# Spectral tokenizer, two attention layers and two expert layers over a batch

A Trainium2 kernel in raw Bass, and a series of changes to it. Each change is traced through the code, then its result is given.

The kernel runs as a series of phases, among them `spectral_norm`, `layer_norm`, `neighbourhood_attention`, `decayed_attention` and `soft_experts`, and most of them open an `nc.Block` with one program per engine. Within a phase `staggered` issues each engine's stages with different leads, so that one engine works on step n while another is some steps ahead. Buffers rotate, in `spectral_norm` over four copies of each tile, and the matrix results go through PSUM. Engines are ordered by counting semaphores: `give_credits` adds 16 to a semaphore at the start, and a wait for `done(n)`, which is n + 17, passes once increment n (from zero) has arrived. A wait for `done(n - 4)` thus protects a buffer that is reused every four steps, and the credits satisfy it in the first steps.

## The inputs

The reference program's inputs, by name, type and shape:

~~~text
x: int32 [32, 512]
L0_tok_freq_bands: float32 [32]
L0_tok_w1: float32 [64, 128]
L0_tok_b1: float32 [128]
L0_tok_gamma: float32 [128]
L0_tok_beta: float32 [128]
L0_tok_w2: float32 [128, 64]
L0_tok_b2: float32 [64]
L0_attn_w_qkv: float32 [64, 192]
L0_attn_b_qkv: float32 [192]
L0_attn_w_proj: float32 [64, 64]
L0_attn_b_proj: float32 [64]
L0_ffn_router_w: float32 [8, 64]
L0_ffn_w1: float32 [8, 64, 64]
L0_ffn_b1: float32 [8, 64]
L0_ffn_w2: float32 [8, 64, 64]
L0_ffn_b2: float32 [8, 64]
L1_attn_Wqkv: float32 [64, 192]
L1_attn_bqkv: float32 [192]
L1_ffn_Wr: float32 [64, 8]
L1_ffn_br: float32 [8]
L1_ffn_W1: float32 [8, 64, 64]
L1_ffn_b1: float32 [8, 64]
L1_ffn_g1: float32 [8, 64]
L1_ffn_be1: float32 [8, 64]
L1_ffn_m1: float32 [8, 64]
L1_ffn_v1: float32 [8, 64]
L1_ffn_W2: float32 [8, 64, 64]
L1_ffn_b2: float32 [8, 64]
L1_ffn_g2: float32 [8, 64]
L1_ffn_be2: float32 [8, 64]
L1_ffn_m2: float32 [8, 64]
L1_ffn_v2: float32 [8, 64]
L1_ffn_Wo: float32 [8, 64, 64]
L1_ffn_bo: float32 [8, 64]
~~~

## The kernel

This version passes the check below. Parts that the changes do not touch are left out, as marked.

~~~python
from contextlib import ExitStack
import numpy as np
import concourse.bass as bass
from concourse import mybir
F32 = mybir.dt.float32
F32R = mybir.dt.float32r
BF16 = mybir.dt.bfloat16
I32 = mybir.dt.int32
ALU = mybir.AluOpType
ACT = mybir.ActivationFunctionType
AX = mybir.AxisListType.X
NB, T, D = 32, 512, 64
NP = NB // 2
HID = 2 * D
NF = D // 2
NE = 8
EP = NE // 2
NH, DH = 8, 8
KW, DIL = 31, 2
TG = T // DIL
QT = 32
NT = TG // QT
WIN = 64
LN_EPS = 1e-5
BN_EPS = 1e-3
NEG = -1.0e30
ALPHA = 0.99
def window_start(t):
    return min(max(t * QT - KW // 2, 0), TG - WIN)
CONST_PARTS = [("ident", 128), ("dft", 4 * 2 * NF), ("shift", T), ("center", 128), ("mean64", 128), ("mean128", 128),
               ("decay", T), ("winmask", 2 * WIN), ("headmask", NH), ("vmask", 18), ("rank", NE),
               ("pick", 2 * EP * 128)]
CONST_AT = {}
# ... lines 34 to 37 left out
CONST_COLS = _at
FIRST_CONST = CONST_AT["center"][0]
# ... lines 40 to 77 left out
def allocate(nc, ctx):
    s = Buffers()
    def sb(name, shape, dt=F32):
        return ctx.enter_context(nc.sbuf_tensor(name, shape, dt))
# ... lines 82 to 111 left out
    s.f1_wo = sb("f1_wo", [128, EP, D])
    s.f1_wdup = sb("f1_wdup", [128, EP, 2, D])
    s.f1_w = s.z[:, NP:NP + EP, :]
    s.f1_r = s.z[:, NP + EP, :]
    s.feat = sb("feat", [128, T])
    s.bn_diag = s.feat[:].rearrange("p (e n) -> p e n", e=EP)
    s.raw = sb("raw", [128, 2048])
    at = 0
    def part(*shape):
        nonlocal at
        n = int(np.prod(shape))
        at += n
        return s.raw[:, at - n:at]
# ... lines 125 to 127 left out
    s.loaded = ctx.enter_context(nc.semaphore("loaded"))
    s.bn_ready = ctx.enter_context(nc.semaphore("bn_ready"))
# ... lines 130 to 133 left out
COLS = {n: i for i, n in enumerate([
# ... lines 135 to 137 left out
def const(s, name, rows=128):
    at, n = CONST_AT[name]
    return s.const[0:rows, at:at + n]
def col(s, name, k=0):
    return s.cols[:, COLS[name] + k:COLS[name] + k + 1]
def cols4(s, name):
    return s.cols[:, COLS[name]:COLS[name] + EP]
# ... lines 145 to 181 left out
def prepare(nc, s, a):
    with ExitStack() as ctx:
        def sb(name, shape, dt=F32):
            return ctx.enter_context(nc.sbuf_tensor(name, shape, dt))
        def sem(name):
            return ctx.enter_context(nc.semaphore(name))
# ... lines 188 to 200 left out
        ps = [ctx.enter_context(nc.psum_tensor(f"prep_ps{n}", [128, 512], F32)) for n in range(5)]
# ... lines 202 to 206 left out
        SIGNAL, SIGNAL_T, POWER, SINCOS, MAG_T = 1, 11, 17, 22, 24
# ... lines 208 to 214 left out
        def _(pool):
            for t in cleared:
                nc.gpsimd.memset(t[:], 0.0).then_inc(zeroed, 1)
            pool.wait_ge(zeroed, len(cleared))
        @block.sync
        def _(sp):
            sp.dma_start(x_in[:], a["x"]).then_inc(x_loaded, 16)
            for dst, src in w1_loads[:-1]:
                sp.dma_start(dst, src).then_inc(w1_loaded, 16)
            sp.wait_ge(other_loaded, 16 * len(others))
        @block.scalar
        def _(sc):
            sc.dma_start(s.const[:, 0:FIRST_CONST], a["const"][:, 0:FIRST_CONST]).then_inc(const_loaded, 16)
            sc.wait_ge(zeroed, 1)
            for dst, src in w1_loads[-1:]:
                sc.dma_start(dst, src, allow_slow_non_contiguous=True).then_inc(w1_loaded, 16)
            for dst, src in others:
                sc.dma_start(dst, src, allow_slow_non_contiguous=True).then_inc(other_loaded, 16)
            sc.preload_act_table_set("sqrt_and_others")
            sc.wait_ge(dve, POWER)
            nc.scalar.activation(mag[:], power[:], ACT.Sqrt).then_inc(act, 1)
        @block.tensor
        def _(te):
            te.wait_ge(const_loaded, 16)
            te.wait_ge(dve, SIGNAL)
            for c in range(4):
                nc.tensor.transpose(ps[0][:, c * NB:(c + 1) * NB], signal[:, c * 128:(c + 1) * 128],
                                    const(s, "ident", NB)[:, 0:NB]).then_inc(pe, 1)
            te.wait_ge(dve, SIGNAL_T)
            dft = const(s, "dft").rearrange("p (c n) -> p c n", c=4)
            for c in range(4):
                nc.tensor.matmul(ps[1][0:NB, 0:2 * NF], signal_t[:, c, :], dft[:, c, :],
                                 start=(c == 0), stop=(c == 3)).then_inc(pe, 1)
            te.wait_ge(dve, SINCOS)
            nc.tensor.transpose(ps[2][:, 0:NB], sincos[:].rearrange("p a b -> p (a b)"),
                                const(s, "ident", NB)[:, 0:NB]).then_inc(pe, 1)
            nc.tensor.transpose(ps[3][0:NF, 0:NB], mag[:], const(s, "ident", NB)[:, 0:NB]).then_inc(pe, 1)
            te.wait_ge(dve, MAG_T)
            nc.tensor.matmul(ps[4][:, 0:NB], w1m[:], mag_t[:], start=True, stop=True).then_inc(pe, 1)
# ... lines 254 to 338 left out
BN_DIAG = 13
CREDITS = 16
def done(n):
    return n + (1 + CREDITS)
def give_credits(eng, *semaphores):
    for sem in semaphores:
        eng.sem_inc(sem, CREDITS)
def row(t, n):
    return t[:, bass.ds(n, 1), :].rearrange("p a b -> p (a b)")
# ... lines 348 to 352 left out
    def of(self, size):
        return self.turn * (self.unroll // size) + self.offset // size
def staggered(eng, count, unroll, *stages):
    most = max(lead for lead, _ in stages)
    for n in range(-most, 0):
        for lead, stage in stages:
            if n + lead >= 0:
                stage(Step(0, n + lead, unroll))
    last = max(1, -(-most // unroll))
    turns = count // unroll - last
    with eng.Fori(0, turns) as turn:
        for k in range(unroll):
            for lead, stage in stages:
                stage(Step(turn, k + lead, unroll))
    for k in range(last * unroll):
        for lead, stage in stages:
            if k + lead < last * unroll:
                stage(Step(turns, k + lead, unroll))
# ... lines 371 to 373 left out
def spectral_norm(nc, s, a):
    with ExitStack() as ctx:
        def sb(name, shape, dt=F32):
            return [ctx.enter_context(nc.sbuf_tensor(f"sn_{name}{k}", shape, dt)) for k in range(4)]
        def ps(name):
            return [ctx.enter_context(nc.psum_tensor(f"sn_{name}{k}", [128, T], F32)) for k in range(4)]
        def sem(name):
            return ctx.enter_context(nc.semaphore("sn_" + name))
        loads = later_loads(s, a)
        wh, wl = sb("wh", [128, HID], F32R), sb("wl", [128, HID], F32R)
        sq, ln, rstd = sb("sq", [128, T]), sb("ln", [128, T]), sb("rstd", [128, T])
        hid, var = ps("hid"), ps("var")
        s_wh, s_wl, s_hid, s_sq, s_var, s_ln, s_rstd, s_z = [sem(x) for x in ("wh", "wl", "hid", "sq", "var", "ln", "rstd", "z")]
        block = ctx.enter_context(nc.Block())
        @block.gpsimd
        def _(pool):
            give_credits(pool, s_wh)
            def weights(at):
                n, k = at.n, at.k
                phase = s.phase[:, bass.ds(n, 1)]
                pool.wait_ge(s_wl, done(n - 4))
                pool.wait_ge(s_hid, done(n - 4))
                nc.gpsimd.tensor_tensor(wh[k][:], s.w1s[:], phase.broadcast_to([128, HID]), ALU.mult).then_inc(s_wh, 1)
            staggered(nc.gpsimd, NB, 4, (0, weights))
            pool.wait_ge(s.loaded, 16 * len(loads))
            nc.gpsimd.tensor_scalar(s.bn_var[:, 0, :], cols4(s, "f1_v1"), BN_EPS, None, ALU.add).then_inc(s.bn_ready, 1)
            nc.gpsimd.tensor_scalar(s.bn_var[:, 1, :], cols4(s, "f1_v2"), BN_EPS, None, ALU.add).then_inc(s.bn_ready, 1)
        @block.sync
        def _(sp):
            for dst, src in loads:
                sp.dma_start(dst, src, allow_slow_non_contiguous=True).then_inc(s.loaded, 16)
        @block.tensor
        def _(te):
            give_credits(te, s_hid, s_var)
            def hidden(at):
                n, k = at.n, at.k
                te.wait_ge(s_wl, done(n))
                te.wait_ge(s_z, done(n - 4))
                nc.tensor.matmul(hid[k][:], wh[k][:], s.shift[:], start=True, stop=False)
                nc.tensor.matmul(hid[k][:], wl[k][:], s.shift[:], start=False, stop=True).then_inc(s_hid, 1)
            def variance(at):
                n, k = at.n, at.k
                te.wait_ge(s_sq, done(n))
                te.wait_ge(s_ln, done(n - 4))
                nc.tensor.matmul(var[k][:], const(s, "mean128"), sq[k][:], start=True, stop=True).then_inc(s_var, 1)
            staggered(nc.tensor, NB, 4, (2, variance), (4, hidden))
        @block.scalar
        def _(sc):
            sc.preload_act_table_set("natural_log_exp_and_others")
            give_credits(sc, s_sq, s_ln, s_rstd)
            def squares(at):
                n, k = at.n, at.k
                sc.wait_ge(s_hid, done(n))
                sc.wait_ge(s_var, done(n - 4))
                nc.scalar.activation(sq[k][:], hid[k][:], ACT.Square, bias=s.tok_bias[:, bass.ds(n, 1)]).then_inc(s_sq, 1)
            def logarithm(at):
                n, k = at.n, at.k
                sc.wait_ge(s_var, done(n))
                sc.wait_ge(s_rstd, done(n - 4))
                nc.scalar.activation(ln[k][:], var[k][:], ACT.Ln, bias=s.eps[:]).then_inc(s_ln, 1)
            def root(at):
                n, k = at.n, at.k
                sc.wait_ge(s_ln, done(n))
                sc.wait_ge(s_z, done(n - 4))
                nc.scalar.activation(rstd[k][:], ln[k][:], ACT.Exp, scale=-0.5).then_inc(s_rstd, 1)
            staggered(nc.scalar, NB, 4, (0, root), (1, logarithm), (3, squares))
            sc.wait_ge(s.bn_ready, 2)
            nc.scalar.activation(s.bn_scale, s.bn_var, ACT.Ln).then_inc(s.bn_ready, 1)
            sc.wait_ge(s.bn_ready, 3)
            nc.scalar.activation(s.bn_scale, s.bn_scale, ACT.Exp, scale=-0.5).then_inc(s.bn_ready, 1)
        @block.vector
        def _(ve):
            give_credits(ve, s_z, s_wl)
            def low(at):
                n, k = at.n, at.k
                ve.wait_ge(s_wh, done(n))
                ve.wait_ge(s_hid, done(n - 4))
                nc.vector.scalar_tensor_tensor(out=wl[k][:], in0=s.w1s[:], scalar=s.phase[:, bass.ds(n, 1)], in1=wh[k][:].bitcast(F32),
                                               op0=ALU.mult, op1=ALU.subtract).then_inc(s_wl, 1)
            def normalise(at):
                n, k = at.n, at.k
                ve.wait_ge(s_rstd, done(n))
                nc.vector.scalar_tensor_tensor(out=row(s.z, n), in0=hid[k][:], scalar=s.tok_bias[:, bass.ds(n, 1)],
                                               in1=rstd[k][:], op0=ALU.add, op1=ALU.mult).then_inc(s_z, 1)
            staggered(nc.vector, NB, 4, (4, low), (0, normalise))
def tokenizer_output(nc, s):
    with ExitStack() as ctx:
        g = [ctx.enter_context(nc.sbuf_tensor(f"to_g{k}", [128, 2, T], F32)) for k in range(4)]
        y = [ctx.enter_context(nc.psum_tensor(f"to_y{k}", [128, T], F32)) for k in range(4)]
        p_scale, p_bias = [ctx.enter_context(nc.psum_tensor("to_" + x, [128, 512], F32)) for x in ("scale", "bias")]
        s_g, s_y, s_h, s_derived, s_last, s_scaled = [ctx.enter_context(nc.semaphore("to_" + x)) for x in ("g", "y", "h", "derived", "last", "scaled")]
        block = ctx.enter_context(nc.Block())
        @block.scalar
        def _(sc):
            give_credits(sc, s_g)
            def gelu(at):
                sc.wait_ge(s_y, done(at.n - 4))
                nc.scalar.activation(g[at.k][:], s.z[:, bass.ds(at.n * 2, 2), :], ACT.Gelu, scale=col(s, "gamma"),
                                     bias=col(s, "beta")).then_inc(s_g, 1)
            staggered(nc.scalar, NP, 4, (0, gelu))
        @block.gpsimd
        def _(pool):
            n = [0]
            def step(ins):
                ins.then_inc(s_derived, 1)
                n[0] += 1
                pool.wait_ge(s_derived, n[0])
            derive_weights(nc, s, step)
        @block.tensor
        def _(te):
            give_credits(te, s_y)
            def product(at):
                te.wait_ge(s_g, done(at.n))
                te.wait_ge(s_h, done(at.n - 4))
                nc.tensor.matmul(y[at.k][0:64, :], s.tok_w2[:], g[at.k][:, 0, :], start=True, stop=True)
                nc.tensor.matmul(y[at.k][64:128, :], s.tok_w2[:], g[at.k][:, 1, :], start=True, stop=True).then_inc(s_y, 1)
            staggered(nc.tensor, NP, 4, (0, product))
            nc.tensor.matmul(p_bias[:, 0:1], s.a0_wp[:], col(s, "a0_bv"), start=True, stop=True).then_inc(s_last, 1)
            te.wait_ge(s_derived, BN_DIAG)
            nc.tensor.matmul(p_scale[:], const(s, "mean128"), s.feat[:], start=True, stop=True).then_inc(s_last, 1)
        @block.vector
        def _(ve):
            give_credits(ve, s_h)
            def bias(at):
                ve.wait_ge(s_y, done(at.n))
                nc.vector.tensor_scalar(row(s.h, at.n), y[at.k][:], col(s, "tok_b2"), None, ALU.add).then_inc(s_h, 1)
            staggered(nc.vector, NP, 4, (0, bias))
            ve.wait_ge(s_last, 1)
            nc.vector.tensor_tensor(col(s, "a0_bp"), p_bias[:, 0:1], col(s, "a0_bp"), ALU.add)
            ve.wait_ge(s_last, 2)
            w2 = s.f1_w2[:].rearrange("p a b -> p (a b)")
            nc.vector.scalar_tensor_tensor(out=w2, in0=p_scale[:], scalar=float(HID), in1=w2, op0=ALU.mult, op1=ALU.mult)
            nc.vector.memset(s.feat[:], 0.0).then_inc(s_scaled, 1)
            ve.wait_ge(s_scaled, 1)
def layer_norm(nc, s, tag, features=False):
    with ExitStack() as ctx:
        def sb(name):
            return [ctx.enter_context(nc.sbuf_tensor(f"{tag}_{name}{k}", [128, T], F32)) for k in range(4)]
        sq, ln, rstd = sb("sq"), sb("ln"), sb("rstd")
        cen, var = [[ctx.enter_context(nc.psum_tensor(f"{tag}_{x}{k}", [128, T], F32)) for k in range(4)] for x in ("cen", "var")]
        s_cen, s_sq, s_var, s_ln, s_rstd, s_z, s_feat = [ctx.enter_context(nc.semaphore(f"{tag}_s_{x}"))
# ... lines 515 to 517 left out
        def _(te):
            give_credits(te, s_cen, s_var)
            def centre(at):
                te.wait_ge(s_z, done(at.n - 4))
                nc.tensor.matmul(cen[at.k][:], const(s, "center"), row(s.h, at.n), start=True, stop=True).then_inc(s_cen, 1)
            def variance(at):
                te.wait_ge(s_sq, done(at.n))
                te.wait_ge(s_ln, done(at.n - 4))
                nc.tensor.matmul(var[at.k][:], const(s, "mean64"), sq[at.k][:], start=True, stop=True).then_inc(s_var, 1)
            staggered(nc.tensor, NP, 4, (2, variance), (4, centre))
        @block.scalar
        def _(sc):
            sc.preload_act_table_set("natural_log_exp_and_others")
            give_credits(sc, s_sq, s_ln, s_rstd)
            def squares(at):
                sc.wait_ge(s_cen, done(at.n))
                sc.wait_ge(s_var, done(at.n - 4))
                nc.scalar.activation(sq[at.k][:], cen[at.k][:], ACT.Square).then_inc(s_sq, 1)
            def logarithm(at):
                sc.wait_ge(s_var, done(at.n))
                sc.wait_ge(s_rstd, done(at.n - 4))
                nc.scalar.activation(ln[at.k][:], var[at.k][:], ACT.Ln, bias=s.eps[:]).then_inc(s_ln, 1)
            def root(at):
                sc.wait_ge(s_ln, done(at.n))
                sc.wait_ge(s_z, done(at.n - 4))
                nc.scalar.activation(rstd[at.k][:], ln[at.k][:], ACT.Exp, scale=-0.5).then_inc(s_rstd, 1)
            staggered(nc.scalar, NP, 4, (0, root), (1, logarithm), (3, squares))
        @block.vector
        def _(ve):
            give_credits(ve, s_z)
            def normalise(at):
                ve.wait_ge(s_rstd, done(at.n))
                nc.vector.tensor_tensor(row(s.z, at.n), cen[at.k][:], rstd[at.k][:], ALU.mult).then_inc(s_z, 1)
            staggered(nc.vector, NP, 4, (0, normalise))
        @block.gpsimd
        def _(pool):
            if features:
                give_credits(pool, s_feat)
                def add(at):
                    pool.wait_ge(s_z, done(at.n))
                    pool.wait_ge(s_feat, done(at.n - 1))
                    nc.gpsimd.tensor_tensor(s.feat[:], s.feat[:], row(s.z, at.n), ALU.add).then_inc(s_feat, 1)
                staggered(nc.gpsimd, NP, 4, (0, add))
def stack_high(nc, s, zs, zrow):
    return pool_copy(nc, s, zs[:], zrow.unsqueeze(1).broadcast_to([128, 2, T]))
def stack_low(nc, zs, zrow, b):
    own, other = slice(64 * b, 64 * b + 64), slice(64 - 64 * b, 128 - 64 * b)
    return nc.vector.tensor_tensor(zs[other, b, :], zrow[own, :], zs[own, b, :].bitcast(F32), ALU.subtract)
def neighbourhood_attention(nc, s):
    with ExitStack() as ctx:
        def sb(name, shape, dt=F32, n=2):
            return [ctx.enter_context(nc.sbuf_tensor(f"na_{name}{k}", shape, dt)) for k in range(n)]
        def ps(name, n=1):
            return [ctx.enter_context(nc.psum_tensor(f"na_{name}{k}", [128, 512], F32)) for k in range(n)]
        def sem(name):
            return ctx.enter_context(nc.semaphore("na_" + name))
        zt, zs = sb("zt", [128, T]), sb("zs", [128, 2, T], F32R)
        q = sb("q", [128, 2, 2, TG])
        kk = sb("k", [128, 2, TG])
        kblk = [s.z[:, NP + NH * k:NP + NH * k + NH, :].rearrange("p h (two t) -> p h two t", two=2) for k in range(2)]
        v = sb("v", [128, 2 * NT, 2, NH // 2, 18])
        diff, e = sb("diff", [128, NH * WIN]), sb("e", [128, NH * WIN])
        rowmax = sb("rowmax", [128, NH])
        et = sb("et", [128, NH // 2, 128])
        rden = sb("rden", [128, NH // 2, 2])
        on = sb("on", [128, 2, D])
        ot = sb("ot", [128, 2, TG])
        p_s, p_t, p_o, p_prep, p_out = ps("ps", 2), ps("pt", 2), ps("po", 2), ps("pprep")[0], ps("pout")[0]
        p_ot = p_out
        s_zt, s_high, s_low, s_prep, s_prepd, s_k, s_score, s_max, s_diff, s_e, s_et, s_etd, s_o, s_rden, s_on, s_ot, s_otd, s_out, s_h, s_zero = [
            sem(x) for x in ("zt", "high", "low", "prep", "prepd", "k", "score", "max", "diff", "e", "et", "etd", "o", "rden", "on", "ot", "otd", "out", "h", "zero")]
        block = ctx.enter_context(nc.Block())
        PREP = 4
        def group(at):
            g = at.k % 8
            return g // 4, g // 2 % 2, g % 2
        def product(i, part):
            return i * PREP + part
        @block.gpsimd
        def _(pool):
            give_credits(pool, s_zt, s_high)
            def copy(at):
                if at.k % 8 == 0:
                    i = at.of(8)
                    pool.wait_ge(s_prep, done(product(i - 2, PREP - 1)))
                    stack_high(nc, s, zs[at.k // 8], row(s.z, i)).then_inc(s_high, 1)
                    pool_copy(nc, s, zt[at.k // 8][:], row(s.z, i)).then_inc(s_zt, 1)
            staggered(nc.gpsimd, 8 * NP, 16, (0, copy))
        @block.tensor
        def _(te):
# ... lines 608 to 630 left out
            def scores(at):
                par, half, b = group(at)
                te.wait_ge(s_diff, done(at.n - 2))
                if at.k % 8 == 0:
                    te.wait_ge(s_k, done(at.of(8)))
                bank = p_s[at.k % 2]
                nc.tensor.matmul(bank[:, 0:NH * WIN], s.ident_b[:], s.winmask[:, half, :, :], start=True, stop=False, skip_group_check=True)
                for c in range(4):
                    t = 4 * half + c
                    w = window_start(t)
                    mm = nc.tensor.matmul(bank[QT * c:QT * c + QT, 0:NH * WIN], q[at.k // 8][:, b, par, t * QT:t * QT + QT],
                                          kblk[at.k // 8][:, :, par, w:w + WIN], start=False, stop=True, skip_group_check=True)
                mm.then_inc(s_score, 1)
# ... lines 644 to 650 left out
            def values(at):
# ... lines 652 to 654 left out
                for c in range(NH // 2):
                    for t in range(4):
                        mm = nc.tensor.matmul(p_o[at.k % 2][QT * t:QT * t + QT, c * 18:c * 18 + 18], et[at.k % 2][0:2 * WIN, c, QT * t:QT * t + QT],
                                              v[at.k // 8][0:2 * WIN, par * NT + 4 * half + t, b, c, :], start=True, stop=True)
                mm.then_inc(s_o, 1)
            def turn(at):
                if at.k % 2 == 1:
                    te.wait_ge(s_on, done(at.n))
                    te.wait_ge(s_otd, done(at.of(2) - 1))
                    if at.k % 8 == 1:
                        te.wait_ge(s_h, done(at.of(8) - 1))
                    nc.tensor.transpose(p_ot[:, 0:128], on[at.k // 2 % 2][:].rearrange("p a b -> p (a b)"), const(s, "ident")).then_inc(s_ot, 1)
            def project(at):
                if at.k % 8 == 7:
                    i = at.of(8)
                    te.wait_ge(s_otd, done(at.of(2)))
                    nc.tensor.matmul(p_out[:], s.a0_wp[:], ot[at.k // 8][:].rearrange("p a b -> p (a b)"), start=True, stop=True).then_inc(s_out, 1)
            staggered(nc.tensor, 8 * NP, 16, (6, transposes), (4, values), (1, project), (2, turn), (9, scores), (16, prepare_pair))
        @block.scalar
        def _(sc):
            sc.preload_act_table_set("natural_log_exp_and_others")
            give_credits(sc, s_e, s_etd, s_otd, s_prepd)
            sc.wait_ge(s_zero, 6)
            def fetch_prepared(at):
                if at.k % 2:
                    return
                part, i, k = at.k // 2 % PREP, at.of(8), at.k // 8
                bank = p_prep
                sc.wait_ge(s_prep, done(product(i, part)))
                if part < 2:
                    if part == 0:
                        sc.wait_ge(s_k, done(i - 2))
                        sc.wait_ge(s_score, done(i * 8 - 9))
                    own = slice(64 * part, 64 * part + 64)
                    by_parity = bank[:].rearrange("p (t two) -> p two t", two=2)
# ... lines 690 to 702 left out
            def exponential(at):
                sc.wait_ge(s_diff, done(at.n))
                sc.wait_ge(s_et, done(at.n - 2))
                nc.scalar.activation(e[at.k % 2][:], diff[at.k % 2][:], ACT.Exp, scale=float(DH) ** -0.5).then_inc(s_e, 1)
            def fetch(at):
                sc.wait_ge(s_et, done(at.n))
                sc.wait_ge(s_o, done(at.n - 2))
                nc.scalar.activation(et[at.k % 2][0:2 * WIN, :, :].rearrange("p a b -> p (a b)"), p_t[at.k % 2][0:2 * WIN, :], ACT.Copy).then_inc(s_etd, 1)
            def fetch_output(at):
                if at.k % 2 == 1:
                    par, half, _ = group(at)
                    sc.wait_ge(s_ot, done(at.of(2)))
                    if at.k % 8 == 1:
                        sc.wait_ge(s_out, done(at.of(8) - 2))
                    nc.scalar.activation(ot[at.k // 8][:, par, half * 128:half * 128 + 128], p_ot[:, 0:128], ACT.Copy).then_inc(s_otd, 1)
            staggered(nc.scalar, 8 * NP, 16, (7, exponential), (5, fetch), (1, fetch_output), (15, fetch_prepared))
        @block.vector
        def _(ve):
            give_credits(ve, s_low, s_max, s_diff, s_k, s_rden, s_on, s_h)
            for t in (*q, *v):
                nc.vector.memset(t[:], 0.0).then_inc(s_zero, 1)
            ve.wait_ge(s_zero, 4)
            for t in v:
                sums = t[:, :, :, :, 16:18].rearrange("p a b c d -> p (a b c) d")
                nc.vector.tensor_tensor(sums, sums, const(s, "vmask")[:, 16:18].unsqueeze(1).broadcast_to([128, 2 * NT * NH, 2]), ALU.add)\
                    .then_inc(s_zero, 1)
            def low(at):
                if at.k % 8 == 0:
                    i = at.of(8)
                    ve.wait_ge(s_high, done(i))
                    stack_low(nc, zs[at.k // 8], row(s.z, i), 0)
                    stack_low(nc, zs[at.k // 8], row(s.z, i), 1).then_inc(s_low, 1)
            def keys_by_head(at):
                part, i, b = at.k % 8, at.of(8), at.k // 8
                if 3 <= part < 6:
                    if part == 3:
                        ve.wait_ge(s_prepd, done(product(i, 1)))
                        ve.wait_ge(s_score, done(i * 8 - 9))
                    for h in ((0, 1), (2, 3, 4), (5, 6, 7))[part - 3]:
                        ins = nc.vector.tensor_scalar(kblk[b][:, h, :, :], kk[b][:], const(s, "headmask")[:, h:h + 1], None, ALU.mult)
                    if part == 5:
                        ins.then_inc(s_k, 1)
            def maximum(at):
                ve.wait_ge(s_score, done(at.n))
# ... lines 747 to 770 left out
def mixture_of_experts(nc, s):
    with ExitStack() as ctx:
        def sb(name, shape, dt=F32, n=2):
            return [ctx.enter_context(nc.sbuf_tensor(f"me_{name}{k}", shape, dt)) for k in range(n)]
        def ps(name, n=2):
            return [ctx.enter_context(nc.psum_tensor(f"me_{name}{k}", [128, T], F32)) for k in range(n)]
# ... lines 777 to 788 left out
        s_zr, s_rl, s_lt, s_rt, s_route, s_gap, s_tanh, s_ctin = [ctx.enter_context(nc.semaphore("me_" + x)) for x in (
            "zr", "rl", "lt", "rt", "route", "gap", "tanh", "s_ctin")]
        ROUTE = 20
        s_zero, s_high, s_low, s_hz, s_t, s_ct, s_w1, s_c, s_g, s_gw, s_w2, s_h = [
            ctx.enter_context(nc.semaphore("me_" + x)) for x in ("zero", "high", "low", "hz", "t", "ct", "w1", "c", "g", "gw", "w2", "h")]
# ... lines 794 to 807 left out
            def prepare(at):
                if at.k % 8 == 0:
                    i, k = at.of(8), at.k // 8
                    pool.wait_ge(s_w1, done(at.n - 9))
                    stack_high(nc, s, zs[k], row(s.z, i)).then_inc(s_high, 1)
                    nc.gpsimd.tensor_tensor(row(s.h, i), row(s.h, i), row(s.z, i), ALU.add).then_inc(s_hz, 1)
# ... lines 814 to 963 left out
            def low(at):
                if at.k % 8 == 0:
                    i = at.of(8)
                    ve.wait_ge(s_high, done(i))
                    stack_low(nc, zs[at.k // 8], row(s.z, i), 0)
                    stack_low(nc, zs[at.k // 8], row(s.z, i), 1).then_inc(s_low, 1)
# ... lines 970 to 981 left out
def decayed_attention(nc, s):
    with ExitStack() as ctx:
        def sb(name, shape, dt=F32, n=4):
            return [ctx.enter_context(nc.sbuf_tensor(f"da_{name}{k}", shape, dt)) for k in range(n)]
        def ps(name, n=1):
            return [ctx.enter_context(nc.psum_tensor(f"da_{name}{k}", [128, T], F32)) for k in range(n)]
# ... lines 988 to 996 left out
        s_zt, s_high, s_low, s_q, s_k, s_ql, s_kh, s_kl, s_v, s_vt, s_s, s_sm, s_o, s_h, s_qh = [
            ctx.enter_context(nc.semaphore("da_" + x)) for x in ("s_zt", "high", "low", "q", "k", "ql", "kh", "kl", "v", "s_vt", "s", "sm", "o", "h", "s_qh")]
        block = ctx.enter_context(nc.Block())
        @block.gpsimd
        def _(pool):
            give_credits(pool, s_zt, s_high)
            def prepare(at):
                i = at.of(2)
                if at.k % 2 == 0:
                    pool.wait_ge(s_v, done(i - 4))
                    pool.wait_ge(s_k, done(at.n - 7))
                    pool_copy(nc, s, zt[at.k // 2][:], row(s.z, i)).then_inc(s_zt, 1)
                    stack_high(nc, s, zs[at.k // 2], row(s.z, i)).then_inc(s_high, 1)
            staggered(nc.gpsimd, NB, 8, (0, prepare))
        @block.tensor
        def _(te):
            give_credits(te, s_q, s_k, s_v, s_s, s_o)
            def queries_keys(at):
                te.wait_ge(s_low, done(at.n))
                z = zs[at.k // 2][:, at.k % 2, :]
                te.wait_ge(s_ql, done(at.n - 1))
                nc.tensor.matmul(p_q[:], s.a1_qkh[:, 0, :], z, start=True, stop=False)
                nc.tensor.matmul(p_q[:], s.a1_qkl[:, 0, :], z, start=False, stop=True).then_inc(s_q, 1)
                te.wait_ge(s_kl, done(at.n - 1))
                nc.tensor.matmul(p_k[:], s.a1_qkh[:, 1, :], z, start=True, stop=False)
                nc.tensor.matmul(p_k[:], s.a1_qkl[:, 1, :], z, start=False, stop=True).then_inc(s_k, 1)
            def values(at):
                if at.k % 2 == 0:
                    i = at.of(2)
                    te.wait_ge(s_zt, done(i))
                    te.wait_ge(s_vt, done(i - 1))
                    for c in range(4):
                        mm = nc.tensor.matmul(p_v[:, c * 128:c * 128 + 128], zt[at.k // 2][:, c * 128:c * 128 + 128], s.a1_wv[:], start=True, stop=True)
                    mm.then_inc(s_v, 1)
            def scores(at):
                te.wait_ge(s_kl, done(at.n))
                te.wait_ge(s_sm, done(4 * at.n - 1))
                for j in range(4):
                    keys = kk[at.k % 4][:, 128 * j:128 * j + 128]
                    nc.tensor.matmul(bank[j], keys, qh[at.k % 4][:, 128 * j:], start=True, stop=False, skip_group_check=True)
                    mm = nc.tensor.matmul(bank[j], keys, ql[at.k % 4][:, 128 * j:], start=False, stop=True, skip_group_check=True)
                    if j != 2:
                        mm.then_inc(s_s, 1)
            def outputs(at):
                b = at.k % 2
                te.wait_ge(s_sm, done(4 * at.n + 3))
                if b == 0:
                    te.wait_ge(s_vt, done(at.of(2)))
                    te.wait_ge(s_h, done(at.of(2) - 2))
                for j in range(4):
                    mm = nc.tensor.matmul(p_o[at.k // 2 % 2][64 * b:64 * b + 64, 128 * j:], vt[at.k // 2][:, j, 64 * b:64 * b + 64], sm[at.k % 2][j],
                                          start=(j == 0), stop=(j == 3), skip_group_check=True)
                mm.then_inc(s_o, 1)
            staggered(nc.tensor, NB, 8, (1, outputs), (3, scores), (6, queries_keys), (6, values))
        @block.scalar
        def _(sc):
            give_credits(sc, s_qh, s_kh)
            def high(at):
                sc.wait_ge(s_q, done(at.n))
                sc.wait_ge(s_s, done(3 * at.n - 10))
                nc.scalar.activation(qh[at.k % 4][:], p_q[:], ACT.Identity, bias=col(s, "a1_bq")).then_inc(s_qh, 1)
                sc.wait_ge(s_k, done(at.n))
                nc.scalar.activation(kk[at.k % 4][:], p_k[:], ACT.Identity, bias=col(s, "a1_bk")).then_inc(s_kh, 1)
            staggered(nc.scalar, NB, 8, (5, high))
# ... lines 1061 to 1063 left out
            def low(at):
                ve.wait_ge(s_high, done(at.of(2)))
                stack_low(nc, zs[at.k // 2], row(s.z, at.of(2)), at.k % 2).then_inc(s_low, 1)
# ... lines 1067 to 1091 left out
def soft_router(nc, s):
    with ExitStack() as ctx:
        def sb(name, shape):
            return ctx.enter_context(nc.sbuf_tensor("sr_" + name, shape, F32))
# ... lines 1096 to 1098 left out
        ps = [ctx.enter_context(nc.psum_tensor(f"sr_p{k}", [128, 4, 128], F32)) for k in range(6)]
        s_p, s_v, s_a = [ctx.enter_context(nc.semaphore("sr_" + x)) for x in ("pe", "dve", "act")]
        block = ctx.enter_context(nc.Block())
        @block.tensor
        def _(te):
            for c in range(4):
                nc.tensor.matmul(ps[0][:, c, :], s.feat[:, c * 128:c * 128 + 128], s.f1_wr[:], start=True, stop=True).then_inc(s_p, 1)
            te.wait_ge(s_v, 8)
            for ep in range(EP):
                for c in range(4):
                    nc.tensor.matmul(ps[1 + ep][:, c, :], wide_w[:, c, 2 * ep:2 * ep + 2, :].rearrange("p a b -> p (a b)"), const(s, "ident"),
                                     start=True, stop=True).then_inc(s_p, 1)
            for ep in range(EP):
                te.wait_ge(s_a, ep + 2)
                nc.tensor.matmul(ps[5][:].rearrange("p a b -> p (a b)"), s.f1_wdup[:, ep, :, :].rearrange("p a b -> p (a b)"), s.f1_w[:, ep, :],
                                 start=(ep == 0), stop=(ep == EP - 1)).then_inc(s_p, 1)
        @block.scalar
        def _(sc):
            sc.preload_act_table_set("natural_log_exp_and_others")
            sc.wait_ge(s_v, 4)
            nc.scalar.activation(w[:], logits[:], ACT.Exp).then_inc(s_a, 1)
            for ep in range(EP):
                sc.wait_ge(s_p, 4 + 4 * (ep + 1))
                nc.scalar.activation(s.f1_w[:, ep, :], ps[1 + ep][:].rearrange("p a b -> p (a b)"), ACT.Copy).then_inc(s_a, 1)
            sc.wait_ge(s_p, 24)
            nc.scalar.activation(s.f1_r, ps[5][:].rearrange("p a b -> p (a b)"), ACT.Copy).then_inc(s_a, 1)
# ... lines 1125 to 1144 left out
def soft_experts(nc, s, out):
    with ExitStack() as ctx:
        def sb(name, shape, dt=F32, n=2):
            return [ctx.enter_context(nc.sbuf_tensor(f"se_{name}{k}", shape, dt)) for k in range(n)]
        def ps(name, n=2):
            return [ctx.enter_context(nc.psum_tensor(f"se_{name}{k}", [128, T], F32)) for k in range(n)]
# ... lines 1151 to 1156 left out
        s_high, s_low, s_hr, s_split, s_w1, s_a1, s_a1h, s_a1l, s_w2, s_a2, s_wo, s_res, s_t, s_rows, *s_out = [
            ctx.enter_context(nc.semaphore("se_" + x)) for x in ("high", "low", "hr", "split", "w1", "s_a1", "s_a1h", "s_a1l", "w2", "s_a2", "wo", "s_res", "t", "s_rows", "out0", "out1")]
        block = ctx.enter_context(nc.Block())
        def where(at):
            return at.k % 8 // EP, at.k % EP
        @block.gpsimd
        def _(pool):
            give_credits(pool, s_high, s_hr)
            nc.gpsimd.tensor_copy(w2h[:], s.f1_w2[:]).then_inc(s_split, 1)
            pool.wait_ge(s_split, 1)
            nc.gpsimd.tensor_tensor(w2l[:], s.f1_w2[:], w2h[:].bitcast(F32), ALU.subtract).then_inc(s_split, 1)
            def prepare(at):
                if at.k % 8 == 0:
                    i, k = at.of(8), at.k // 8
                    pool.wait_ge(s_w1, done(at.n - 9))
                    stack_high(nc, s, zs[k], row(s.z, i)).then_inc(s_high, 1)
                    nc.gpsimd.tensor_tensor(row(s.h, i), row(s.h, i), s.f1_r, ALU.add).then_inc(s_hr, 1)
            staggered(nc.gpsimd, 8 * NP, 16, (0, prepare))
        @block.tensor
        def _(te):
            give_credits(te, s_w1, s_w2, s_wo, s_t)
            te.wait_ge(s_split, 2)
            def first(at):
                b, ep = where(at)
                if at.k % 8 == 0:
                    te.wait_ge(s_low, done(at.of(8)))
                te.wait_ge(s_a1h, done(at.n - 2))
                z = zs[at.k // 8][:, b, :]
# ... lines 1185 to 1206 left out
                        mm = nc.tensor.transpose(p_t[:, c * 128:c * 128 + 128], res[at.k // 8][:, c::4], const(s, "ident"))
                    mm.then_inc(s_t, 1)
            staggered(nc.tensor, 8 * NP, 16, (8, first), (5, second), (3, third), (1, turn))
        @block.scalar
        def _(sc):
            give_credits(sc, s_a1, s_a1h, s_rows)
            def relu(at):
                _, ep = where(at)
                sc.wait_ge(s_w1, done(at.n))
                sc.wait_ge(s_a1l, done(at.n - 2))
                sc.wait_ge(s_w2, done(at.n - 4))
                scale, shift = col(s, "f1_g1", ep), col(s, "f1_be1", ep)
                nc.scalar.activation(a1[at.k % 2][:], p_1[at.k % 2][:], ACT.Relu, scale=scale, bias=shift).then_inc(s_a1, 1)
                nc.scalar.activation(a1h[at.k % 4][:], p_1[at.k % 2][:], ACT.Relu, scale=scale, bias=shift).then_inc(s_a1h, 1)
            def fetch(at):
                if at.k % 8 == 7:
                    i = at.of(8)
                    sc.wait_ge(s_t, done(i))
                    sc.wait_ge(s_out[at.k // 8], at.of(16) * 16 + 16)
                    nc.scalar.activation(rows[at.k // 8][:].rearrange("p b t c -> p t b c"), p_t[:].rearrange("p (t b c) -> p t b c", t=4, b=2),
                                         ACT.Copy).then_inc(s_rows, 1)
            staggered(nc.scalar, 8 * NP, 16, (7, relu), (0, fetch))
        @block.vector
        def _(ve):
            give_credits(ve, s_low, s_a1l, s_a2, s_res)
            def low(at):
                if at.k % 8 == 0:
                    i = at.of(8)
                    ve.wait_ge(s_high, done(i))
                    stack_low(nc, zs[at.k // 8], row(s.z, i), 0)
                    stack_low(nc, zs[at.k // 8], row(s.z, i), 1).then_inc(s_low, 1)
            def split(at):
                ve.wait_ge(s_a1, done(at.n))
                ve.wait_ge(s_a1h, done(at.n))
                ve.wait_ge(s_w2, done(at.n - 4))
                nc.vector.tensor_tensor(a1l[at.k % 4][:], a1[at.k % 2][:], a1h[at.k % 4][:].bitcast(F32), ALU.subtract).then_inc(s_a1l, 1)
            def weigh(at):
                _, ep = where(at)
                ve.wait_ge(s_w2, done(at.n))
                ve.wait_ge(s_wo, done(at.n - 4))
                nc.vector.scalar_tensor_tensor(out=a2[at.k % 4][:], in0=p_2[at.k % 2][:], scalar=col(s, "f1_be2", ep), in1=s.f1_w[:, ep, :],
                                               op0=ALU.max, op1=ALU.mult).then_inc(s_a2, 1)
            def residual(at):
                if at.k % 8 == 7:
# ... lines 1251 to 1257 left out
        def _(sp):
            for x in s_out:
                sp.sem_inc(x, 16)
            def store(at):
                sp.wait_ge(s_rows, done(at.n))
                sp.dma_start(out[bass.ds(at.n * 2, 2), :, :].rearrange("b (p t) c -> p b (t c)", t=4),
                             rows[at.k][:].rearrange("p b t c -> p b (t c)")).then_inc(s_out[at.k], 16)
            staggered(nc.sync, NP, 2, (0, store))
            for x in s_out:
                sp.wait_ge(x, 16 * (1 + NP // 2))
def build(nc, a, out):
    with ExitStack() as ctx:
        s = allocate(nc, ctx)
        prepare(nc, s, a)
        spectral_norm(nc, s, a)
        tokenizer_output(nc, s)
        layer_norm(nc, s, "ln0")
        neighbourhood_attention(nc, s)
        layer_norm(nc, s, "ln1")
        mixture_of_experts(nc, s)
        layer_norm(nc, s, "ln2")
        decayed_attention(nc, s)
        layer_norm(nc, s, "ln3", features=True)
        soft_router(nc, s)
        soft_experts(nc, s, out)
_INS = ['x', 'L0_tok_freq_bands', 'L0_tok_w1', 'L0_tok_b1', 'L0_tok_gamma', 'L0_tok_beta', 'L0_tok_w2', 'L0_tok_b2',
# ... lines 1284 to 1287 left out
def kernel(**inputs):
# ... lines 1289 to 1292 left out
    for name in _INS + ["const"]:
        array = constants() if name == "const" else np.ascontiguousarray(inputs[name])
        arrays[f"in_{name}"] = array
        aps[name] = nc.dram_tensor(f"in_{name}", array.shape, mybir.dt.from_np(array.dtype), kind="ExternalInput").ap()
    out = nc.dram_tensor("out", (NB, T, D), F32, kind="ExternalOutput").ap()
# ... lines 1298 to 1301 left out
~~~

## The check

Each version is built for the chip and then run in the instruction-level simulator with its race detector on. The run must end, and the outputs must be finite and agree with the reference within bounds. A version can fail by a data race (a PSUM bank conflict among them), a semaphore race, a deadlock, NaN or inf, wrong values, a read of memory that it has not written, or a refusal by the build. The simulator fills memory that was never written with NaN and refuses most reads of bytes that still belong to an earlier tile.

## Change 1, to the kernel above

This one passes the check and is taken as given; a later change starts from it.

~~~diff
--- before.py
+++ after.py
@@ -115,7 +115,7 @@
     s.f1_r = s.z[:, NP + EP, :]
     s.feat = sb("feat", [128, T])
     s.bn_diag = s.feat[:].rearrange("p (e n) -> p e n", e=EP)
-    s.raw = sb("raw", [128, 2048])
+    s.raw = sb("raw", [128, 2 * NE * D + 128 + 4 * D + EP * D + 2 * D + 3 * 2 * EP])
     at = 0
     def part(*shape):
         nonlocal at
@@ -505,7 +505,12 @@
             nc.vector.scalar_tensor_tensor(out=w2, in0=p_scale[:], scalar=float(HID), in1=w2, op0=ALU.mult, op1=ALU.mult)
             nc.vector.memset(s.feat[:], 0.0).then_inc(s_scaled, 1)
             ve.wait_ge(s_scaled, 1)
-def layer_norm(nc, s, tag, features=False):
+def window_buffers(nc, ctx):
+    q = [ctx.enter_context(nc.sbuf_tensor(f"na_q{k}", [128, 2, 2, TG], F32)) for k in range(2)]
+    v = [ctx.enter_context(nc.sbuf_tensor(f"na_v{k}", [128, 2 * NT, 2, NH // 2, 18], F32))
+         for k in range(2)]
+    return q, v
+def layer_norm(nc, s, tag, features=False, windows=None):
     with ExitStack() as ctx:
         def sb(name):
             return [ctx.enter_context(nc.sbuf_tensor(f"{tag}_{name}{k}", [128, T], F32)) for k in range(4)]
@@ -551,6 +556,16 @@
             staggered(nc.vector, NP, 4, (0, normalise))
         @block.gpsimd
         def _(pool):
+            if windows:
+                q, v = windows
+                for t in (*q, *v):
+                    nc.gpsimd.memset(t[:], 0.0).then_inc(s_feat, 1)
+                pool.wait_ge(s_feat, 4)
+                for t in v:
+                    sums = t[:, :, :, :, 16:18].rearrange("p a b c d -> p (a b c) d")
+                    nc.gpsimd.tensor_tensor(sums, sums, const(s, "vmask")[:, 16:18].unsqueeze(1).broadcast_to([128, 2 * NT * NH, 2]), ALU.add)\
+                        .then_inc(s_feat, 1)
+                pool.wait_ge(s_feat, 6)
             if features:
                 give_credits(pool, s_feat)
                 def add(at):
@@ -563,7 +578,7 @@
 def stack_low(nc, zs, zrow, b):
     own, other = slice(64 * b, 64 * b + 64), slice(64 - 64 * b, 128 - 64 * b)
     return nc.vector.tensor_tensor(zs[other, b, :], zrow[own, :], zs[own, b, :].bitcast(F32), ALU.subtract)
-def neighbourhood_attention(nc, s):
+def neighbourhood_attention(nc, s, q, v):
     with ExitStack() as ctx:
         def sb(name, shape, dt=F32, n=2):
             return [ctx.enter_context(nc.sbuf_tensor(f"na_{name}{k}", shape, dt)) for k in range(n)]
@@ -572,10 +587,8 @@
         def sem(name):
             return ctx.enter_context(nc.semaphore("na_" + name))
         zt, zs = sb("zt", [128, T]), sb("zs", [128, 2, T], F32R)
-        q = sb("q", [128, 2, 2, TG])
         kk = sb("k", [128, 2, TG])
         kblk = [s.z[:, NP + NH * k:NP + NH * k + NH, :].rearrange("p h (two t) -> p h two t", two=2) for k in range(2)]
-        v = sb("v", [128, 2 * NT, 2, NH // 2, 18])
         diff, e = sb("diff", [128, NH * WIN]), sb("e", [128, NH * WIN])
         rowmax = sb("rowmax", [128, NH])
         et = sb("et", [128, NH // 2, 128])
@@ -674,7 +687,6 @@
         def _(sc):
             sc.preload_act_table_set("natural_log_exp_and_others")
             give_credits(sc, s_e, s_etd, s_otd, s_prepd)
-            sc.wait_ge(s_zero, 6)
             def fetch_prepared(at):
                 if at.k % 2:
                     return
@@ -719,13 +731,6 @@
         @block.vector
         def _(ve):
             give_credits(ve, s_low, s_max, s_diff, s_k, s_rden, s_on, s_h)
-            for t in (*q, *v):
-                nc.vector.memset(t[:], 0.0).then_inc(s_zero, 1)
-            ve.wait_ge(s_zero, 4)
-            for t in v:
-                sums = t[:, :, :, :, 16:18].rearrange("p a b c d -> p (a b c) d")
-                nc.vector.tensor_tensor(sums, sums, const(s, "vmask")[:, 16:18].unsqueeze(1).broadcast_to([128, 2 * NT * NH, 2]), ALU.add)\
-                    .then_inc(s_zero, 1)
             def low(at):
                 if at.k % 8 == 0:
                     i = at.of(8)
@@ -1030,8 +1035,9 @@
                     mm.then_inc(s_v, 1)
             def scores(at):
                 te.wait_ge(s_kl, done(at.n))
-                te.wait_ge(s_sm, done(4 * at.n - 1))
                 for j in range(4):
+                    if j < 3:
+                        te.wait_ge(s_sm, done(4 * at.n + (-4, -3, -1)[j]))
                     keys = kk[at.k % 4][:, 128 * j:128 * j + 128]
                     nc.tensor.matmul(bank[j], keys, qh[at.k % 4][:, 128 * j:], start=True, stop=False, skip_group_check=True)
                     mm = nc.tensor.matmul(bank[j], keys, ql[at.k % 4][:, 128 * j:], start=False, stop=True, skip_group_check=True)
@@ -1271,8 +1277,10 @@
         prepare(nc, s, a)
         spectral_norm(nc, s, a)
         tokenizer_output(nc, s)
-        layer_norm(nc, s, "ln0")
-        neighbourhood_attention(nc, s)
+        with ExitStack() as inner:
+            q, v = window_buffers(nc, inner)
+            layer_norm(nc, s, "ln0", windows=(q, v))
+            neighbourhood_attention(nc, s, q, v)
         layer_norm(nc, s, "ln1")
         mixture_of_experts(nc, s)
         layer_norm(nc, s, "ln2")
~~~

## Change 2, to the kernel above

~~~diff
--- before.py
+++ after.py
@@ -115,7 +115,7 @@
     s.f1_r = s.z[:, NP + EP, :]
     s.feat = sb("feat", [128, T])
     s.bn_diag = s.feat[:].rearrange("p (e n) -> p e n", e=EP)
-    s.raw = sb("raw", [128, 2048])
+    s.raw = sb("raw", [128, 2 * NE * D + 128 + 4 * D + EP * D + 2 * D + 3 * 2 * EP])
     at = 0
     def part(*shape):
         nonlocal at
@@ -381,20 +381,25 @@
             return ctx.enter_context(nc.semaphore("sn_" + name))
         loads = later_loads(s, a)
         wh, wl = sb("wh", [128, HID], F32R), sb("wl", [128, HID], F32R)
-        sq, ln, rstd = sb("sq", [128, T]), sb("ln", [128, T]), sb("rstd", [128, T])
+        cen, sq, ln, rstd = [sb(x, [128, T]) for x in ("cen", "sq", "ln", "rstd")]
         hid, var = ps("hid"), ps("var")
-        s_wh, s_wl, s_hid, s_sq, s_var, s_ln, s_rstd, s_z = [sem(x) for x in ("wh", "wl", "hid", "sq", "var", "ln", "rstd", "z")]
+        s_wh, s_wl, s_hid, s_cen, s_sq, s_var, s_ln, s_rstd, s_z = [sem(x) for x in ("wh", "wl", "hid", "cen", "sq", "var", "ln", "rstd", "z")]
         block = ctx.enter_context(nc.Block())
         @block.gpsimd
         def _(pool):
-            give_credits(pool, s_wh)
+            give_credits(pool, s_wh, s_sq)
             def weights(at):
                 n, k = at.n, at.k
                 phase = s.phase[:, bass.ds(n, 1)]
                 pool.wait_ge(s_wl, done(n - 4))
                 pool.wait_ge(s_hid, done(n - 4))
                 nc.gpsimd.tensor_tensor(wh[k][:], s.w1s[:], phase.broadcast_to([128, HID]), ALU.mult).then_inc(s_wh, 1)
-            staggered(nc.gpsimd, NB, 4, (0, weights))
+            def squares(at):
+                n, k = at.n, at.k
+                pool.wait_ge(s_cen, done(n))
+                pool.wait_ge(s_var, done(n - 4))
+                nc.gpsimd.tensor_tensor(sq[k][:], cen[k][:], cen[k][:], ALU.mult).then_inc(s_sq, 1)
+            staggered(nc.gpsimd, NB, 4, (7, weights), (3, squares))
             pool.wait_ge(s.loaded, 16 * len(loads))
             nc.gpsimd.tensor_scalar(s.bn_var[:, 0, :], cols4(s, "f1_v1"), BN_EPS, None, ALU.add).then_inc(s.bn_ready, 1)
             nc.gpsimd.tensor_scalar(s.bn_var[:, 1, :], cols4(s, "f1_v2"), BN_EPS, None, ALU.add).then_inc(s.bn_ready, 1)
@@ -408,7 +413,7 @@
             def hidden(at):
                 n, k = at.n, at.k
                 te.wait_ge(s_wl, done(n))
-                te.wait_ge(s_z, done(n - 4))
+                te.wait_ge(s_cen, done(n - 4))
                 nc.tensor.matmul(hid[k][:], wh[k][:], s.shift[:], start=True, stop=False)
                 nc.tensor.matmul(hid[k][:], wl[k][:], s.shift[:], start=False, stop=True).then_inc(s_hid, 1)
             def variance(at):
@@ -416,16 +421,11 @@
                 te.wait_ge(s_sq, done(n))
                 te.wait_ge(s_ln, done(n - 4))
                 nc.tensor.matmul(var[k][:], const(s, "mean128"), sq[k][:], start=True, stop=True).then_inc(s_var, 1)
-            staggered(nc.tensor, NB, 4, (2, variance), (4, hidden))
+            staggered(nc.tensor, NB, 4, (2, variance), (5, hidden))
         @block.scalar
         def _(sc):
             sc.preload_act_table_set("natural_log_exp_and_others")
-            give_credits(sc, s_sq, s_ln, s_rstd)
-            def squares(at):
-                n, k = at.n, at.k
-                sc.wait_ge(s_hid, done(n))
-                sc.wait_ge(s_var, done(n - 4))
-                nc.scalar.activation(sq[k][:], hid[k][:], ACT.Square, bias=s.tok_bias[:, bass.ds(n, 1)]).then_inc(s_sq, 1)
+            give_credits(sc, s_ln, s_rstd)
             def logarithm(at):
                 n, k = at.n, at.k
                 sc.wait_ge(s_var, done(n))
@@ -436,14 +436,19 @@
                 sc.wait_ge(s_ln, done(n))
                 sc.wait_ge(s_z, done(n - 4))
                 nc.scalar.activation(rstd[k][:], ln[k][:], ACT.Exp, scale=-0.5).then_inc(s_rstd, 1)
-            staggered(nc.scalar, NB, 4, (0, root), (1, logarithm), (3, squares))
+            staggered(nc.scalar, NB, 4, (0, root), (1, logarithm))
             sc.wait_ge(s.bn_ready, 2)
             nc.scalar.activation(s.bn_scale, s.bn_var, ACT.Ln).then_inc(s.bn_ready, 1)
             sc.wait_ge(s.bn_ready, 3)
             nc.scalar.activation(s.bn_scale, s.bn_scale, ACT.Exp, scale=-0.5).then_inc(s.bn_ready, 1)
         @block.vector
         def _(ve):
-            give_credits(ve, s_z, s_wl)
+            give_credits(ve, s_z, s_wl, s_cen)
+            def centre(at):
+                n, k = at.n, at.k
+                ve.wait_ge(s_hid, done(n))
+                ve.wait_ge(s_sq, done(n - 4))
+                nc.vector.tensor_scalar(cen[k][:], hid[k][:], s.tok_bias[:, bass.ds(n, 1)], None, ALU.add).then_inc(s_cen, 1)
             def low(at):
                 n, k = at.n, at.k
                 ve.wait_ge(s_wh, done(n))
@@ -453,9 +458,8 @@
             def normalise(at):
                 n, k = at.n, at.k
                 ve.wait_ge(s_rstd, done(n))
-                nc.vector.scalar_tensor_tensor(out=row(s.z, n), in0=hid[k][:], scalar=s.tok_bias[:, bass.ds(n, 1)],
-                                               in1=rstd[k][:], op0=ALU.add, op1=ALU.mult).then_inc(s_z, 1)
-            staggered(nc.vector, NB, 4, (4, low), (0, normalise))
+                nc.vector.tensor_tensor(row(s.z, n), cen[k][:], rstd[k][:], ALU.mult).then_inc(s_z, 1)
+            staggered(nc.vector, NB, 4, (0, normalise), (4, centre), (6, low))
 def tokenizer_output(nc, s):
     with ExitStack() as ctx:
         g = [ctx.enter_context(nc.sbuf_tensor(f"to_g{k}", [128, 2, T], F32)) for k in range(4)]
@@ -1030,8 +1034,9 @@
                     mm.then_inc(s_v, 1)
             def scores(at):
                 te.wait_ge(s_kl, done(at.n))
-                te.wait_ge(s_sm, done(4 * at.n - 1))
                 for j in range(4):
+                    if j < 3:
+                        te.wait_ge(s_sm, done(4 * at.n + (-4, -3, -1)[j]))
                     keys = kk[at.k % 4][:, 128 * j:128 * j + 128]
                     nc.tensor.matmul(bank[j], keys, qh[at.k % 4][:, 128 * j:], start=True, stop=False, skip_group_check=True)
                     mm = nc.tensor.matmul(bank[j], keys, ql[at.k % 4][:, 128 * j:], start=False, stop=True, skip_group_check=True)
~~~

In `spectral_norm`, vector now writes `cen`, gpsimd squares it and `normalise` multiplies it by `rstd`; `s.raw` is resized, and `scores` in `decayed_attention` waits on `s_sm` per `j`. Two things are to be checked: whether `normalise` and `squares` have finished with `cen[k]` before `centre` rewrites it, and whether each `bank[j]` has been read before `scores` overwrites it.

The vector line is `staggered(nc.vector, NB, 4, (0, normalise), (4, centre), (6, low))`. Ahead of the loop it issues `centre` 0 to 3 and `low` 0 to 5. The loop opens with `normalise` 0, which reads `cen[0]`, and then `centre` 4, which writes `cen[0]` again.

`centre` 4 waits for `s_hid` at `done(4)` = 21 and `s_sq` at `done(0)` = 17. The second count covers `squares` 0. `hidden` 4 in turn waited for `low` 4 and `centre` 0, both issued before `normalise` 0. `normalise` 0 adds only to `s_z`, and the one wait left on `s_z` is in `root`, so nothing that `centre` 4 waits for covers that read. Only the order of the two on the vector queue is left, and the race detector asks for a counted wait.

The three `s_sm` waits of `scores` lie in `decayed_attention`, many phases later, so they are not reached first. The write to `cen[0]` is unordered against the read in `normalise`.

Verdict: it fails with a data race.

Result: the version failed with a data race.

~~~text
RaceCondition: Single-core race (core 0)
WRITE(sn_cen0) without proper synchronization with prior op READ(sn_cen0) which is DVE instruction #37, but this WRITE is only synchronized with DVE instructions through #34.
Prior Instruction I-629 : DVE TensorTensor out=[dt.float32@z_set:R[DVE_tmp_634][[16384, 128], [1, 512]]] in=[dt.float32@sn_cen0_set:[[512, 128], [1, 512]], dt.float32@sn_rstd0_set:[[512, 128], [1, 512]]] op=AluOpType.mult  update:S[sn_z]++1
[cut]
~~~

## Change 3, to the kernel above

This one passes the check and is taken as given; a later change starts from it.

~~~diff
--- before.py
+++ after.py
@@ -115,7 +115,7 @@
     s.f1_r = s.z[:, NP + EP, :]
     s.feat = sb("feat", [128, T])
     s.bn_diag = s.feat[:].rearrange("p (e n) -> p e n", e=EP)
-    s.raw = sb("raw", [128, 2048])
+    s.raw = sb("raw", [128, 2 * NE * D + 128 + 4 * D + EP * D + 2 * D + 3 * 2 * EP])
     at = 0
     def part(*shape):
         nonlocal at
@@ -381,20 +381,25 @@
             return ctx.enter_context(nc.semaphore("sn_" + name))
         loads = later_loads(s, a)
         wh, wl = sb("wh", [128, HID], F32R), sb("wl", [128, HID], F32R)
-        sq, ln, rstd = sb("sq", [128, T]), sb("ln", [128, T]), sb("rstd", [128, T])
+        cen, sq, ln, rstd = [sb(x, [128, T]) for x in ("cen", "sq", "ln", "rstd")]
         hid, var = ps("hid"), ps("var")
-        s_wh, s_wl, s_hid, s_sq, s_var, s_ln, s_rstd, s_z = [sem(x) for x in ("wh", "wl", "hid", "sq", "var", "ln", "rstd", "z")]
+        s_wh, s_wl, s_hid, s_cen, s_sq, s_var, s_ln, s_rstd, s_z = [sem(x) for x in ("wh", "wl", "hid", "cen", "sq", "var", "ln", "rstd", "z")]
         block = ctx.enter_context(nc.Block())
         @block.gpsimd
         def _(pool):
-            give_credits(pool, s_wh)
+            give_credits(pool, s_wh, s_sq)
             def weights(at):
                 n, k = at.n, at.k
                 phase = s.phase[:, bass.ds(n, 1)]
                 pool.wait_ge(s_wl, done(n - 4))
                 pool.wait_ge(s_hid, done(n - 4))
                 nc.gpsimd.tensor_tensor(wh[k][:], s.w1s[:], phase.broadcast_to([128, HID]), ALU.mult).then_inc(s_wh, 1)
-            staggered(nc.gpsimd, NB, 4, (0, weights))
+            def squares(at):
+                n, k = at.n, at.k
+                pool.wait_ge(s_cen, done(n))
+                pool.wait_ge(s_var, done(n - 4))
+                nc.gpsimd.tensor_tensor(sq[k][:], cen[k][:], cen[k][:], ALU.mult).then_inc(s_sq, 1)
+            staggered(nc.gpsimd, NB, 4, (7, weights), (3, squares))
             pool.wait_ge(s.loaded, 16 * len(loads))
             nc.gpsimd.tensor_scalar(s.bn_var[:, 0, :], cols4(s, "f1_v1"), BN_EPS, None, ALU.add).then_inc(s.bn_ready, 1)
             nc.gpsimd.tensor_scalar(s.bn_var[:, 1, :], cols4(s, "f1_v2"), BN_EPS, None, ALU.add).then_inc(s.bn_ready, 1)
@@ -408,7 +413,7 @@
             def hidden(at):
                 n, k = at.n, at.k
                 te.wait_ge(s_wl, done(n))
-                te.wait_ge(s_z, done(n - 4))
+                te.wait_ge(s_cen, done(n - 4))
                 nc.tensor.matmul(hid[k][:], wh[k][:], s.shift[:], start=True, stop=False)
                 nc.tensor.matmul(hid[k][:], wl[k][:], s.shift[:], start=False, stop=True).then_inc(s_hid, 1)
             def variance(at):
@@ -416,16 +421,11 @@
                 te.wait_ge(s_sq, done(n))
                 te.wait_ge(s_ln, done(n - 4))
                 nc.tensor.matmul(var[k][:], const(s, "mean128"), sq[k][:], start=True, stop=True).then_inc(s_var, 1)
-            staggered(nc.tensor, NB, 4, (2, variance), (4, hidden))
+            staggered(nc.tensor, NB, 4, (2, variance), (5, hidden))
         @block.scalar
         def _(sc):
             sc.preload_act_table_set("natural_log_exp_and_others")
-            give_credits(sc, s_sq, s_ln, s_rstd)
-            def squares(at):
-                n, k = at.n, at.k
-                sc.wait_ge(s_hid, done(n))
-                sc.wait_ge(s_var, done(n - 4))
-                nc.scalar.activation(sq[k][:], hid[k][:], ACT.Square, bias=s.tok_bias[:, bass.ds(n, 1)]).then_inc(s_sq, 1)
+            give_credits(sc, s_ln, s_rstd)
             def logarithm(at):
                 n, k = at.n, at.k
                 sc.wait_ge(s_var, done(n))
@@ -436,14 +436,20 @@
                 sc.wait_ge(s_ln, done(n))
                 sc.wait_ge(s_z, done(n - 4))
                 nc.scalar.activation(rstd[k][:], ln[k][:], ACT.Exp, scale=-0.5).then_inc(s_rstd, 1)
-            staggered(nc.scalar, NB, 4, (0, root), (1, logarithm), (3, squares))
+            staggered(nc.scalar, NB, 4, (0, root), (1, logarithm))
             sc.wait_ge(s.bn_ready, 2)
             nc.scalar.activation(s.bn_scale, s.bn_var, ACT.Ln).then_inc(s.bn_ready, 1)
             sc.wait_ge(s.bn_ready, 3)
             nc.scalar.activation(s.bn_scale, s.bn_scale, ACT.Exp, scale=-0.5).then_inc(s.bn_ready, 1)
         @block.vector
         def _(ve):
-            give_credits(ve, s_z, s_wl)
+            give_credits(ve, s_z, s_wl, s_cen)
+            def centre(at):
+                n, k = at.n, at.k
+                ve.wait_ge(s_hid, done(n))
+                ve.wait_ge(s_sq, done(n - 4))
+                ve.wait_ge(s_z, done(n - 4))
+                nc.vector.tensor_scalar(cen[k][:], hid[k][:], s.tok_bias[:, bass.ds(n, 1)], None, ALU.add).then_inc(s_cen, 1)
             def low(at):
                 n, k = at.n, at.k
                 ve.wait_ge(s_wh, done(n))
@@ -453,9 +459,8 @@
             def normalise(at):
                 n, k = at.n, at.k
                 ve.wait_ge(s_rstd, done(n))
-                nc.vector.scalar_tensor_tensor(out=row(s.z, n), in0=hid[k][:], scalar=s.tok_bias[:, bass.ds(n, 1)],
-                                               in1=rstd[k][:], op0=ALU.add, op1=ALU.mult).then_inc(s_z, 1)
-            staggered(nc.vector, NB, 4, (4, low), (0, normalise))
+                nc.vector.tensor_tensor(row(s.z, n), cen[k][:], rstd[k][:], ALU.mult).then_inc(s_z, 1)
+            staggered(nc.vector, NB, 4, (0, normalise), (4, centre), (6, low))
 def tokenizer_output(nc, s):
     with ExitStack() as ctx:
         g = [ctx.enter_context(nc.sbuf_tensor(f"to_g{k}", [128, 2, T], F32)) for k in range(4)]
@@ -1030,8 +1035,9 @@
                     mm.then_inc(s_v, 1)
             def scores(at):
                 te.wait_ge(s_kl, done(at.n))
-                te.wait_ge(s_sm, done(4 * at.n - 1))
                 for j in range(4):
+                    if j < 3:
+                        te.wait_ge(s_sm, done(4 * at.n + (-4, -3, -1)[j]))
                     keys = kk[at.k % 4][:, 128 * j:128 * j + 128]
                     nc.tensor.matmul(bank[j], keys, qh[at.k % 4][:, 128 * j:], start=True, stop=False, skip_group_check=True)
                     mm = nc.tensor.matmul(bank[j], keys, ql[at.k % 4][:, 128 * j:], start=False, stop=True, skip_group_check=True)
~~~

## Change 4, on top of change 3

~~~diff
--- before.py
+++ after.py
@@ -448,7 +448,6 @@
                 n, k = at.n, at.k
                 ve.wait_ge(s_hid, done(n))
                 ve.wait_ge(s_sq, done(n - 4))
-                ve.wait_ge(s_z, done(n - 4))
                 nc.vector.tensor_scalar(cen[k][:], hid[k][:], s.tok_bias[:, bass.ds(n, 1)], None, ALU.add).then_inc(s_cen, 1)
             def low(at):
                 n, k = at.n, at.k
@@ -460,7 +459,7 @@
                 n, k = at.n, at.k
                 ve.wait_ge(s_rstd, done(n))
                 nc.vector.tensor_tensor(row(s.z, n), cen[k][:], rstd[k][:], ALU.mult).then_inc(s_z, 1)
-            staggered(nc.vector, NB, 4, (0, normalise), (4, centre), (6, low))
+            staggered(nc.vector, NB, 4, (0, normalise), (6, low), (4, centre))
 def tokenizer_output(nc, s):
     with ExitStack() as ctx:
         g = [ctx.enter_context(nc.sbuf_tensor(f"to_g{k}", [128, 2, T], F32)) for k in range(4)]
~~~

The wait on `s_z` is removed from `centre` in `spectral_norm`, and the vector engine now issues `low` before `centre` in each step. Two things are to be checked: whether `normalise` has finished reading `cen[k]` before `centre` four steps later rewrites it, and whether `low` ahead of `centre` leaves no cycle through `s_wh`, `s_hid` and `s_cen`.

The vector line is now `staggered(nc.vector, NB, 4, (0, normalise), (6, low), (4, centre))`. The loop opens with `normalise` 0, which reads `cen[0]`, then `low` 6, then `centre` 4, which writes `cen[0]` again. `centre` 4 keeps two waits, `s_hid` at `done(4)` = 21 and `s_sq` at `done(0)` = 17.

Count 17 of `s_sq` covers the read by `squares` 0. Count 21 of `s_hid` comes from `hidden` 4, which waited for `low` 4 and `centre` 0, and both were issued ahead of `normalise` 0. `normalise` 0 adds only to `s_z`, which only `root` still waits on. `low` 6 between the two waits for `s_wh` and for `s_hid` at `done(2)`, not for `s_z`. The order on the vector queue alone is left, and for this pair the race detector asks for a counted wait.

As for a circle, `low` n+6 needs `weights` n+6 and `hidden` n+2, and `centre` n+4 needs `hidden` n+4, all issued in earlier steps, so the swap closes none. The engines run on to `centre` 4, whose write races with the read in `normalise` 0.

Verdict: it fails with a data race.

Result: the version failed with a data race.

~~~text
RaceCondition: Single-core race (core 0)
WRITE(sn_cen0) without proper synchronization with prior op READ(sn_cen0) which is DVE instruction #37, but this WRITE is only synchronized with DVE instructions through #33.
Prior Instruction I-629 : DVE TensorTensor out=[dt.float32@z_set:R[DVE_tmp_634][[16384, 128], [1, 512]]] in=[dt.float32@sn_cen0_set:[[512, 128], [1, 512]], dt.float32@sn_rstd0_set:[[512, 128], [1, 512]]] op=AluOpType.mult  update:S[sn_z]++1
[cut]
~~~

## Change 5, on top of change 1

~~~diff
--- before.py
+++ after.py
@@ -597,8 +597,8 @@
         ot = sb("ot", [128, 2, TG])
         p_s, p_t, p_o, p_prep, p_out = ps("ps", 2), ps("pt", 2), ps("po", 2), ps("pprep")[0], ps("pout")[0]
         p_ot = p_out
-        s_zt, s_high, s_low, s_prep, s_prepd, s_k, s_score, s_max, s_diff, s_e, s_et, s_etd, s_o, s_rden, s_on, s_ot, s_otd, s_out, s_h, s_zero = [
-            sem(x) for x in ("zt", "high", "low", "prep", "prepd", "k", "score", "max", "diff", "e", "et", "etd", "o", "rden", "on", "ot", "otd", "out", "h", "zero")]
+        s_zt, s_high, s_low, s_prep, s_prepd, s_k, s_score, s_max, s_diff, s_e, s_et, s_etd, s_o, s_rden, s_on, s_ot, s_otd, s_out, s_h = [
+            sem(x) for x in ("zt", "high", "low", "prep", "prepd", "k", "score", "max", "diff", "e", "et", "etd", "o", "rden", "on", "ot", "otd", "out", "h")]
         block = ctx.enter_context(nc.Block())
         PREP = 4
         def group(at):
@@ -1168,9 +1168,6 @@
         @block.gpsimd
         def _(pool):
             give_credits(pool, s_high, s_hr)
-            nc.gpsimd.tensor_copy(w2h[:], s.f1_w2[:]).then_inc(s_split, 1)
-            pool.wait_ge(s_split, 1)
-            nc.gpsimd.tensor_tensor(w2l[:], s.f1_w2[:], w2h[:].bitcast(F32), ALU.subtract).then_inc(s_split, 1)
             def prepare(at):
                 if at.k % 8 == 0:
                     i, k = at.of(8), at.k // 8
@@ -1216,6 +1213,7 @@
         @block.scalar
         def _(sc):
             give_credits(sc, s_a1, s_a1h, s_rows)
+            nc.scalar.activation(w2h[:], s.f1_w2[:], ACT.Copy).then_inc(s_split, 1)
             def relu(at):
                 _, ep = where(at)
                 sc.wait_ge(s_w1, done(at.n))
@@ -1235,6 +1233,8 @@
         @block.vector
         def _(ve):
             give_credits(ve, s_low, s_a1l, s_a2, s_res)
+            ve.wait_ge(s_split, 1)
+            nc.vector.tensor_tensor(w2l[:], s.f1_w2[:], w2h[:].bitcast(F32), ALU.subtract).then_inc(s_split, 1)
             def low(at):
                 if at.k % 8 == 0:
                     i = at.of(8)
~~~

In `soft_experts`, the split of `s.f1_w2` moves from gpsimd to a scalar `ACT.Copy` into `w2h` and a vector subtraction into `w2l`, and the `s_zero` semaphore of `neighbourhood_attention` is dropped. Two things are to be checked: whether `s_split` orders `w2h` before the subtraction and both before the matmuls, and whether the `ACT.Copy` leaves in `w2h` the high part that `w2l` completes.

`s_split` gets no credits, so it starts at 0. The scalar engine issues the `ACT.Copy` into `w2h` right after its `give_credits`, behind no wait, and adds 1. Vector stands at `ve.wait_ge(s_split, 1)`, then reads `w2h`, writes `w2l` and adds 1. The gpsimd lines that added before are gone, so the second count can come only from the subtraction, which itself follows the first. `te.wait_ge(s_split, 2)` stands ahead of the tensor engine's `staggered`, so every matmul comes after both writes.

The `ACT.Copy` has no scale or bias, and the ScalarE page of the Trainium skill lists copy among the functions present in every table set. The subtraction takes `w2h[:].bitcast(F32)`, the bits really stored, so `w2l` is the remainder of `s.f1_w2` however the scalar engine rounds; `a1h` and `a1l` are split in the same way by scalar and vector.

In `neighbourhood_attention` the unpacking now has 19 names for 19 created semaphores, and the lines that used `s_zero` are already absent from the version it starts from.

Verdict: it passes the check.

Result: the version passed the check.
